# A change to a kernel

A Trainium2 kernel in raw Bass for eight cores. Each change is traced through the code before it is run; then its result is given, and at the end why.

## The inputs

From the reference program:

~~~python
kernel_name = 'mk_prb_d1_jaxref_1024_563fd7'
~~~

The reference program's inputs, by name, type and shape, before any split over the cores:

~~~text
L0_attn_x: float32 [8, 8192, 1024]
L0_attn_Wp: float32 [1024, 3072]
L0_attn_bp: float32 [3072]
L0_attn_Wu: float32 [1024, 1024]
L0_attn_bu: float32 [1024]
L0_attn_Wo: float32 [1024, 1024]
L0_attn_bo: float32 [1024]
L0_ffn_slot_init: float32 [64, 1024]
L0_ffn_w1: float32 [2048, 512]
L0_ffn_b1: float32 [512]
L0_ffn_w2: float32 [512, 64]
L0_ffn_b2: float32 [64]
L0_ffn_tau: float32 [1]
L0_ffn_Wih: float32 [3072, 1024]
L0_ffn_Whh: float32 [3072, 1024]
L0_ffn_bih: float32 [3072]
L0_ffn_bhh: float32 [3072]
L0_ffn_wq: float32 [1024, 256]
L0_ffn_bq: float32 [256]
L0_ffn_wk: float32 [1024, 256]
L0_ffn_bk: float32 [256]
L0_ffn_wv: float32 [1024, 1024]
L0_ffn_bv: float32 [1024]
L0_ffn_ln_g: float32 [1024]
L0_ffn_ln_b: float32 [1024]
L0_ffn_wvp: float32 [1024, 1024]
L0_ffn_bvp: float32 [1024]
L0_ffn_wo: float32 [1024, 1024]
L0_ffn_bo: float32 [1024]
~~~

## The kernel

This version passes the check below. Parts that the changes do not touch are left out, as marked.

~~~python
import numpy as np
import ml_dtypes
from contextlib import ExitStack
import concourse.bass as bass
import concourse.mybir as mybir
from concourse.bass_utils import run_bass_kernel_spmd
from concourse.hw_specs import get_activation_tables
def _act_set_idx(nc, funcs):
    for idx, fs in enumerate(get_activation_tables(nc.m.arch).values()):
        if all(f in fs for f in funcs):
            return idx
    raise ValueError(f"no activation table set contains {funcs}")
def _load_tab(eng, idx):
    return eng.add_instruction(mybir.InstLoadActFuncSet(
        name=eng.bass.get_next_instruction_name(),
        act_func_set_id=idx, ins=[], outs=[]))
F32 = mybir.dt.float32
BF16 = mybir.dt.bfloat16
AF = mybir.ActivationFunctionType
ALU = mybir.AluOpType
AX = mybir.AxisListType
T = 8192
TP = 512
NPH = T // TP
TPT = TP // 128
ND = 8
EPS = 1e-5
DQS = float(256 ** -0.5)
ORDER = [NPH - 2, NPH - 1] + list(range(NPH - 2))
NSPILL = NPH - 2
ROUTE = [max(10 + 6 * p, 8 * (p - 2) + 2) for p in range(NPH)]
NORM = {1: 3}
NORM.update((q, max(11 + 6 * (q - 2), 8 * (q - 3) + 4)) for q in range(2, NPH))
GH = (5, 7, 9)
NXB = 5
NYB = 5
BIAS_SEL = [((0, 6), 64), ((1, 7), 64), ((2, 8), 64), ((3, 9), 64),
            ((10,), 64), ((11,), 64),
            ((4,), 64), ((5,), 64),
            ((12,), 64), ((13,), 64),
            ((14, 16), 128), ((15, 17), 128)]
BIAS_ROWS = 18
CPACK = 64 + 128 + 57 + 64
BIAS_OFF = [sum(w for _, w in BIAS_SEL[:i]) for i in range(len(BIAS_SEL) + 1)]
SEMS = (
    ["ld_const", "ld_rows", "ld_w1t", "ld_w1s", "ld_w2", "ld_s0", "ld_bias"]
    + [f"ld_wp{j}" for j in range(ND)]
    + ["ld_x0", "ld_x1", "ld_xf0", "ld_xf1", "ld_xf2", "st_ys0", "st_ys1"]
    + [f"ld_cw{i}" for i in range(2)] + ["ld_xw0", "ld_xw1", "ld_tw", "ld_fw", "ld_wqk", "ld_wv",
                                         "ld_wvp", "ld_wo2", "ld_Wo"]
    + [f"ld_xo{i}" for i in range(NXB)] + [f"ld_ys{i}" for i in range(NYB)]
    + [f"st_o{i}" for i in range(NXB)]
    + ["pe_s0T", "pe_bh", "pe_xT", "pe_h", "pe_l", "pe_slot", "pe_aT", "pe_w", "pe_k", "pe_u",
       "pe_gh", "pe_den", "pe_siT", "pe_gi", "pe_snT", "pe_qk", "pe_sc", "pe_atT", "pe_v",
       "pe_c", "pe_st", "pe_yT", "pe_svT", "pe_svw", "pe_o"]
    + ["ve_pre", "ve_s0f", "ve_smf", "ve_biash", "ve_mom", "ve_xnf", "ve_l", "ve_max8",
       "ve_alpha", "ve_b", "ve_ys", "ve_gh", "ve_den", "ve_si", "ve_sif", "ve_rz", "ve_nin",
       "ve_snew", "ve_snf", "ve_scmax", "ve_attn", "ve_atT", "ve_y", "ve_yvar", "ve_y0",
       "ve_ylnf", "ve_svT", "ve_add"]
    + ["se_tau", "se_ln", "se_rs", "se_exps", "se_hf", "se_aT", "se_g", "se_s",
       "se_rz", "se_n", "se_qk", "se_scexp", "se_v", "se_yst", "se_yrst", "se_svw"]
)
def turns(p):
    return 64 * ((p - 2) // 3 + 1)
def w_bank(g):
    return g % 4
def sync_program(sy, t, sem):
    def load_x(p):
        for h in range(2):
            if p >= 1:
                sy.wait_ge(sem["se_ln"], 4 * (p - 1) + 2 * h + 2)
            sy.dma_start(out=t.x_sl[:, h, :, :],
                         in_=t.i_x[p * TP + h * 256:p * TP + (h + 1) * 256, :]
                         .rearrange("(n p) d -> p n d", p=128)).then_inc(sem[f"ld_x{h}"], 16)
    def transpose_xn(p):
        sy.wait_ge(sem["se_ln"], 4 * p + 4)
        if p >= 3:
            sy.wait_ge(sem["pe_u"], (p - 2) * ND)
            sy.wait_ge(sem["pe_h"], (p - 2) * 4)
        for i in range(TPT):
            sy.dma_start_transpose(out=t.xn_f[:, p % 3, :, i * 128:(i + 1) * 128],
                                   in_=t.xn_tm[:, p % 3, i, :]).then_inc(sem[f"ld_xf{p % 3}"], 16)
    load_x(0)
    sy.dma_start(out=t.cpack, in_=t.i_cpack).then_inc(sem["ld_const"], 16)
    sy.wait_ge(sem["ld_wp1"], 16)
    load_x(1)
    sy.dma_start(out=t.bias_s, in_=t.i_sel).then_inc(sem["ld_rows"], 16)
    sy.dma_start(out=t.s0_h[0:64, :], in_=t.i_slot[:, 0:512]).then_inc(sem["ld_rows"], 16)
    sy.dma_start(out=t.s0_h[64:128, :], in_=t.i_slot[:, 512:1024]).then_inc(sem["ld_rows"], 16)
    load_x(2)
    for J in range(NPH * ND):
        ph, j = divmod(J, ND)
        for q in range(2, NPH):
            if NORM[q] + 3 == J:
                transpose_xn(q)
                if q + 1 < NPH:
                    load_x(q + 1)
        if j == ND - 1 and ph < NSPILL:
            sy.wait_ge(sem["ve_ys"], ph * ND + ND)
            sy.dma_start(out=t.d_ys[ph], in_=t.ys[:, ph % 2, :, :]).then_inc(
                sem[f"st_ys{ph % 2}"], 16)
    def load_xo(n):
        q = ORDER[n]
        for h in range(2):
            sy.dma_start(out=t.xo[n % NXB][:, 2 * h:2 * h + 2, :],
                         in_=t.i_x[q * TP + h * 256:q * TP + (h + 1) * 256, :]
                         .rearrange("(n p) d -> p n d", p=128)).then_inc(
                sem[f"ld_xo{n % NXB}"], 16)
    def load_ys(n):
        sy.dma_start(out=t.yo[n % NYB], in_=t.d_ys[ORDER[n]]).then_inc(sem[f"ld_ys{n % NYB}"], 16)
    sy.wait_ge(sem["st_ys0"], 16 * (NSPILL // 2))
    sy.wait_ge(sem["st_ys1"], 16 * (NSPILL // 2))
    sy.wait_ge(sem["pe_v"], 1)
    load_xo(0)
    load_ys(4)
    sy.wait_ge(sem["pe_u"], NPH * ND)
    load_xo(1)
    sy.wait_ge(sem["pe_svT"], 1)
    load_ys(2)
    load_xo(2)
    load_ys(3)
    load_xo(3)
    sy.wait_ge(sem["pe_svw"], 1)
    load_xo(4)
    for n in range(5, NPH):
        sy.wait_ge(sem["pe_o"], (n - NYB) * TPT + TPT)
        load_ys(n)
        sy.wait_ge(sem[f"st_o{n % NXB}"], 64 * (n // NXB))
        load_xo(n)
    for i in range(NXB):
        sy.wait_ge(sem[f"st_o{i}"], 64 * len(range(i, NPH, NXB)))
def gpsimd_program(gp, t, sem):
    gp.dma_start(out=t.s0_bf[0:64, :], in_=t.i_slot[:, 0:512]).then_inc(sem["ld_s0"], 16)
    gp.dma_start(out=t.s0_bf[64:128, :], in_=t.i_slot[:, 512:1024]).then_inc(sem["ld_s0"], 16)
    gp.wait_ge(sem["ld_x0"], 16)
    for j in range(ND):
        if j >= 2:
            gp.wait_ge(sem[f"ld_wp{j - 2}"], 16)
        gp.dma_start(out=t.wp[:, j], in_=t.i_wp_pk[:, j * 3072:(j + 1) * 3072]).then_inc(
            sem[f"ld_wp{j}"], 16)
    gp.wait_ge(sem["ld_wp6"], 16)
    gp.dma_start(out=t.cw[:, 0], in_=t.i_w1s_pk.rearrange("p (k f) -> p k f", k=ND)).then_inc(
        sem["ld_w1s"], 16)
    gp.dma_start(out=t.w1t, in_=t.i_w1t_pk.rearrange("p (k f) -> p k f", k=ND)).then_inc(
        sem["ld_w1t"], 16)
    gp.dma_start(out=t.w2, in_=t.i_w2_pk.rearrange("p (k f) -> p k f", k=4)).then_inc(
        sem["ld_w2"], 16)
    gp.dma_start(out=t.bias_t[0:6, :], in_=t.i_bih.rearrange("(a b) -> a b", a=6)).then_inc(
        sem["ld_bias"], 16)
    gp.dma_start(out=t.bias_t[6:12, :], in_=t.i_bhh.rearrange("(a b) -> a b", a=6)).then_inc(
        sem["ld_bias"], 16)
    gp.dma_start(out=t.bias_t[12:14, :], in_=t.i_bv.rearrange("(a b) -> a b", a=2)).then_inc(
        sem["ld_bias"], 16)
    gp.dma_start(out=t.bias_t[14:16, :], in_=t.i_bo.rearrange("(a b) -> a b", a=2)).then_inc(
        sem["ld_bias"], 16)
    gp.dma_start(out=t.bias_t[16:18, :], in_=t.i_bof.rearrange("(a b) -> a b", a=2)).then_inc(
        sem["ld_bias"], 16)
    def jt(ap, i):
        return ap.rearrange("p (jt k f) -> p jt k f", jt=6, k=ND)[:, i]
    def pair(ap, i):
        for f in range(2):
            gp.dma_start(out=t.cw[:, f], in_=jt(ap, 2 * i + f)).then_inc(sem[f"ld_cw{f}"], 16)
    gp.wait_ge(sem["pe_bh"], 1)
    gp.wait_ge(sem["ld_xf0"], turns(3))
    pair(t.i_Whh_pk, 0)
    gp.wait_ge(sem["pe_gh"], 1)
    gp.wait_ge(sem["ld_xf1"], turns(7))
    pair(t.i_Whh_pk, 1)
    gp.wait_ge(sem["pe_gh"], 2)
    gp.wait_ge(sem["ld_xf0"], turns(9))
    pair(t.i_Whh_pk, 2)
    gp.wait_ge(sem["pe_gh"], 3)
    gp.wait_ge(sem["ld_xf1"], turns(10))
    pair(t.i_Wih_pk, 0)
    gp.wait_ge(sem["pe_slot"], 14)
    gp.wait_ge(sem["ld_xf2"], turns(14))
    gp.dma_start(out=t.tw, in_=jt(t.i_Wih_pk, 4)).then_inc(sem["ld_tw"], 16)
    gp.wait_ge(sem["se_ln"], NPH * 4)
    gp.wait_ge(sem["ld_xf0"], turns(15))
    for i in range(2):
        gp.dma_start(out=t.xw[:, i], in_=jt(t.i_Wih_pk, 2 + i)).then_inc(sem[f"ld_xw{i}"], 16)
    gp.wait_ge(sem["pe_h"], NPH * 4)
    gp.dma_start(out=t.wqk[:, :, 0:256], in_=t.i_wq_pk.rearrange("p (k f) -> p k f", k=ND)
                 ).then_inc(sem["ld_wqk"], 16)
    gp.dma_start(out=t.wqk[:, :, 256:512], in_=t.i_wk_pk.rearrange("p (k f) -> p k f", k=ND)
                 ).then_inc(sem["ld_wqk"], 16)
    gp.wait_ge(sem["pe_u"], 14 * ND)
    gp.dma_start(out=t.xn_f[:, 1], in_=jt(t.i_Wih_pk, 5)).then_inc(sem["ld_fw"], 16)
    wv = t.i_wv_pk.rearrange("p (k f c) -> p k f c", k=ND, f=2)
    gp.wait_ge(sem["pe_slot"], 15)
    gp.dma_start(out=t.wv[0], in_=wv[:, :, 0]).then_inc(sem["ld_wv"], 16)
    gp.wait_ge(sem["pe_slot"], NPH)
    gp.dma_start(out=t.wv[1], in_=wv[:, :, 1]).then_inc(sem["ld_wv"], 16)
    gp.wait_ge(sem["pe_gi"], 3)
    gp.dma_start(out=t.wvp, in_=t.i_wvp_pk.rearrange("p (k f) -> p k f", k=ND)).then_inc(
        sem["ld_wvp"], 16)
    gp.dma_start(out=t.wo2, in_=t.i_wo2_pk.rearrange("p (k f) -> p k f", k=ND)).then_inc(
        sem["ld_wo2"], 16)
    gp.wait_ge(sem["pe_u"], 15 * ND)
    gp.dma_start(out=t.Wo, in_=t.i_Wo_pk.rearrange("p (k f) -> p k f", k=ND)).then_inc(
        sem["ld_Wo"], 16)
def tensor_program(pe, t, sem):
    W, X, S = t.bank[0:4], t.bank[5:8], t.bank[4]
    Xb = [x.bitcast(BF16) for x in X]
    def xn_transposes(p, i):
        if 4 * p + i >= 2:
            pe.wait_ge(sem["ve_xnf"], 4 * p + i - 1)
        pe.wait_ge(sem["se_ln"], 4 * p + i + 1)
        for k in range(ND):
            mm = pe.transpose(Xb[i % 2][:, k * 128:(k + 1) * 128],
                              t.xn_tm[:, p, i, k * 128:(k + 1) * 128], t.ident)
        mm.then_inc(sem["pe_xT"], 1)
    def slot_init_T():
        pe.wait_ge(sem["ld_s0"], 32)
        for c in range(4):
            mm = pe.transpose(Xb[2][:, c * 128:(c + 1) * 128], t.s0_bf[:, c * 128:(c + 1) * 128],
                              t.ident)
        mm.then_inc(sem["pe_s0T"], 1)
    def slot_mean():
        pe.wait_ge(sem["ld_w1s"], 16)
        pe.wait_ge(sem["ve_smf"], 1)
        for jh in range(4):
            for k in range(ND):
                mm = pe.matmul(X[1][:, jh:jh + 1], t.cw[:, 0, k, jh * 128:(jh + 1) * 128],
                               t.sm_fb[:, k % 4, k // 4:k // 4 + 1], start=(k == 0),
                               stop=(k == ND - 1))
        mm.then_inc(sem["pe_bh"], 1)
    def slots(p):
        pe.wait_ge(sem["ve_alpha"], p + 1)
        for i in range(TPT):
            for f in range(2):
                mm = pe.matmul(S[f * 64:(f + 1) * 64, :], t.al_bf[:, i, :],
                               t.xn_tm[:, p % 3, i, f * 512:(f + 1) * 512],
                               start=(p == 0 and i == 0), stop=(p == NPH - 1 and i == TPT - 1))
        mm.then_inc(sem["pe_slot"], 1)
        pe.wait_ge(sem["se_hf"], p * 4 + 3)
        if p in GH:
            pe.wait_ge(sem["ve_gh"], GH.index(p) + 1)
        for a in range(2):
            mm = pe.transpose(Xb[1][:, a * 128:(a + 1) * 128],
                              t.al_bf[:, 2 * a:2 * a + 2, :].rearrange("p a s -> p (a s)"),
                              t.ident)
        mm.then_inc(sem["pe_aT"], 1)
    def xn_landed(p):
        if p < 2:
            pe.wait_ge(sem["ve_xnf"], 4 * p + 4)
        else:
            pe.wait_ge(sem[f"ld_xf{p % 3}"], turns(p))
    def hidden(p, jh):
        if jh == 0:
            if p == 0:
                pe.wait_ge(sem["ld_w1t"], 16)
                pe.wait_ge(sem["ve_s0f"], 1)
            else:
                pe.wait_ge(sem["se_hf"], p * 4)
            xn_landed(p)
        elif jh == 1:
            if p >= 1:
                pe.wait_ge(sem["ve_l"], p)
        elif jh == 2:
            if p == 0:
                pe.wait_ge(sem["ve_biash"], 1)
            else:
                pe.wait_ge(sem["se_aT"], p)
        else:
            pe.wait_ge(sem["se_hf"], p * 4 + 1)
        x = (2, 0, 1, 2)[jh]
        for k in range(ND):
            mm = pe.matmul(X[x], t.w1t[:, k, jh * 128:(jh + 1) * 128], t.xn_f[:, p % 3, k, :],
                           start=(k == 0), stop=(k == ND - 1))
        mm.then_inc(sem["pe_h"], 1)
    def logits(p):
        if p == 0:
            pe.wait_ge(sem["ld_w2"], 16)
        pe.wait_ge(sem["se_hf"], p * 4 + 4)
        for i in range(TPT):
            for kh in range(4):
                mm = pe.matmul(X[0][:, i * 64:(i + 1) * 64], t.h_f[:, kh, i * 128:(i + 1) * 128],
                               t.w2[:, kh, :], start=(kh == 0), stop=(kh == 3))
        mm.then_inc(sem["pe_l"], 1)
    def gate_group(ph, j, c):
        g = ph * 24 + 3 * j + c
        if ph == 0 and c == 0:
            pe.wait_ge(sem[f"ld_wp{j}"], 16)
        if j == 0 and c == 0:
            xn_landed(ph)
        if g >= 4:
            pe.wait_ge(sem[("se_g", "se_s", "ve_b")[(g - 4) % 3]], (g - 4) // 3 + 1)
        for k in range(ND):
            mm = pe.matmul(W[w_bank(g)], t.wp[:, j].rearrange("p (c k m) -> p c k m", c=3, k=ND)[:, c, k],
                           t.xn_f[:, ph % 3, k, :], start=(k == 0), stop=(k == ND - 1))
        mm.then_inc(sem[("pe_w", "pe_k", "pe_u")[c]], 1)
    def bias(ps, which, stop=True):
        rows, w = BIAS_SEL[which]
        return pe.matmul(ps, t.bias_s[:, BIAS_OFF[which]:BIAS_OFF[which] + w], t.bias_t,
                         start=False, stop=stop)
    def slot_hidden(gate):
        pe.wait_ge(sem["se_hf"], GH[gate] * 4 + 3)
        if gate == 0:
            pe.wait_ge(sem["ld_bias"], 16 * 5)
# ... lines 301 to 311 left out
    def st_den():
        pe.wait_ge(sem["ve_den"], 1)
        pe.wait_ge(sem["ve_l"], NPH)
        pe.matmul(X[0][:, 0:1], t.pair_m, t.den, start=True, stop=True).then_inc(sem["pe_den"], 1)
    def st_si_T():
        pe.wait_ge(sem["ve_si"], 1)
        for c in range(4):
            mm = pe.transpose(Xb[1][:, c * 128:(c + 1) * 128], t.tb[:, c * 128:(c + 1) * 128], t.ident)
        mm.then_inc(sem["pe_siT"], 1)
# ... lines 321 to 342 left out
    def st_snew_T():
        pe.wait_ge(sem["ve_snew"], 1)
        for c in range(4):
            mm = pe.transpose(Xb[0][:, c * 128:(c + 1) * 128], t.tb[:, c * 128:(c + 1) * 128], t.ident)
        mm.then_inc(sem["pe_snT"], 1)
    def st_qk():
        pe.wait_ge(sem["ve_snf"], 1)
        pe.wait_ge(sem["ld_wqk"], 32)
        for m in range(2):
            for dq in range(2):
                for k in range(ND):
                    mm = pe.matmul(X[1][:, m * 128 + dq * 64:m * 128 + (dq + 1) * 64],
                                   t.wqk[:, k, m * 256 + dq * 128:m * 256 + (dq + 1) * 128],
                                   t.snf[:, k % 4, (k // 4) * 64:(k // 4 + 1) * 64],
                                   start=(k == 0), stop=(k == ND - 1))
        mm.then_inc(sem["pe_qk"], 1)
    def st_scores():
        pe.wait_ge(sem["se_qk"], 1)
        for dq in range(2):
            mm = pe.matmul(X[2][0:64, 0:64], t.q_bf[:, dq, :], t.k_bf[:, dq, :],
                           start=(dq == 0), stop=(dq == 1))
        mm.then_inc(sem["pe_sc"], 1)
    def st_v():
        pe.wait_ge(sem["ld_wv"], 32)
        for k in range(ND):
            for f in range(2):
                pe.matmul(X[0][f * 64:(f + 1) * 64, :],
                          t.snf[:, k % 4, (k // 4) * 64:(k // 4 + 1) * 64],
                          t.wv[f][:, k, :], start=(k == 0), stop=False)
        for f in range(2):
            mm = bias(X[0][f * 64:(f + 1) * 64, :], 8 + f)
        mm.then_inc(sem["pe_v"], 1)
    def st_attn_T():
        pe.wait_ge(sem["ve_attn"], 1)
        pe.transpose(Xb[2][:, 0:64], t.attn[:, :, :].rearrange("p a s -> p (a s)"),
                     t.ident[0:64, 0:64]).then_inc(sem["pe_atT"], 1)
    def st_comm():
        pe.wait_ge(sem["ve_atT"], 1)
        pe.wait_ge(sem["se_v"], 1)
        pe.matmul(X[1][0:64, :], t.attnT[0:64, :], t.v_bf[0:64, :], start=True, stop=True)
        pe.matmul(X[2][64:128, :], t.attnT[64:128, :], t.v_bf[64:128, :],
                  start=True, stop=True).then_inc(sem["pe_c"], 1)
    def st_y_stats():
        pe.wait_ge(sem["se_yst"], 1)
        pe.matmul(X[0][:, 0:2], t.pair_m, t.yst, start=True, stop=True).then_inc(sem["pe_st"], 1)
    def st_y_T():
        pe.wait_ge(sem["ve_y0"], 1)
        for c in range(4):
            mm = pe.transpose(Xb[1][:, c * 128:(c + 1) * 128], t.tb[:, c * 128:(c + 1) * 128], t.ident)
        mm.then_inc(sem["pe_yT"], 1)
    def st_sv():
        pe.wait_ge(sem["ve_ylnf"], 1)
        pe.wait_ge(sem["ld_wvp"], 16)
        for f in range(ND):
            for k in range(ND):
                mm = pe.matmul(X[2][:, f * 64:(f + 1) * 64], t.wvp[:, k, f * 128:(f + 1) * 128],
                               t.fT[:, k % 4, (k // 4) * 64:(k // 4 + 1) * 64],
                               start=(k == 0), stop=(k == ND - 1))
        mm.then_inc(sem["pe_svT"], 1)
    def st_svw():
        pe.wait_ge(sem["ve_svT"], 1)
        pe.wait_ge(sem["ld_wo2"], 16)
        for f in range(2):
            for k in range(ND):
                pe.matmul(X[1 + f], t.svT[:, k, :], t.wo2[:, k, f * 512:(f + 1) * 512],
                          start=(k == 0), stop=False)
            mm = bias(X[1 + f], 10 + f)
        mm.then_inc(sem["pe_svw"], 1)
# ... lines 411 to 456 left out
                    elif g == 3:
                        st_v()
                    elif g == 8:
                        st_attn_T()
                    elif g == 10:
                        st_comm()
                    elif g == 14:
                        st_y_stats()
                    elif g == 20:
                        st_y_T()
                    elif g == 23:
                        st_sv()
    def out_ys(n, i):
        if n == 0 and i == 0:
            pe.wait_ge(sem["ld_Wo"], 16)
            pe.wait_ge(sem["se_s"], NPH * ND)
        if n == 0 and i == 1:
            pe.wait_ge(sem["ve_b"], NPH * ND)
        if n == 0 and i == 3:
            pe.wait_ge(sem["se_svw"], 1)
        if n == 1 and i == 0:
            pe.wait_ge(sem["ve_ys"], NPH * ND)
        if n >= 2 and i == 0:
            pe.wait_ge(sem[f"ld_ys{n % NYB}"], 16 * len(range(n % NYB if n % NYB >= 2 else n % NYB + NYB,
                                                              n + 1, NYB)))
        if n >= 1:
            pe.wait_ge(sem["ve_add"], (n - 1) * TPT + i + 1)
        for k in range(ND):
            for f in range(2):
                pe.matmul(t.bank[2 * i + f], t.yo[n % NYB][:, k, i * 128:(i + 1) * 128],
                          t.Wo[:, k, f * 512:(f + 1) * 512], start=(k == 0), stop=False)
    def out_slots(n, a):
        q = ORDER[n]
        for f in range(2):
            for b in range(2):
                mm = pe.matmul(t.bank[4 * a + 2 * b + f],
                               t.alT[b * 64:(b + 1) * 64, (2 * q + a) * 128:(2 * q + a + 1) * 128],
                               t.svw[b * 64:(b + 1) * 64, f * 512:(f + 1) * 512],
                               start=False, stop=True)
                if f == 1:
                    mm.then_inc(sem["pe_o"], 1)
    for n in range(NPH):
        out_ys(n, 0)
        out_ys(n, 1)
        if n == 0:
            st_svw()
            out_ys(n, 2)
            pe.wait_ge(sem["se_svw"], 1)
        out_slots(n, 0)
        if n > 0:
            out_ys(n, 2)
        out_ys(n, 3)
        out_slots(n, 1)
def vector_program(ve, t, sem):
    W, X, S = t.bank[0:4], t.bank[5:8], t.bank[4]
    Xb = [x.bitcast(BF16) for x in X]
    def stats(q, i):
        ve.wait_ge(sem[f"ld_x{i // 2}"], 16 * (q + 1))
        for c in range(2):
            ve.bn_stats(t.bn[:, i, c, :], t.x_sl[:, i // 2, i % 2, c * 512:(c + 1) * 512])
        ve.drain()
        ve.bn_aggr(t.mv[:, i, :], t.bn[:, i, :, :].rearrange("p c s -> p (c s)"))
    def moments(q, i0, i1):
        if q >= 1:
            ve.wait_ge(sem["se_rs"], q + 1)
        ve.drain()
        ve.tensor_scalar(t.nm[:, i0:i1], t.mv[:, i0:i1, 0], -1.0, None, ALU.mult)
        ve.tensor_scalar(t.vv[:, i0:i1], t.mv[:, i0:i1, 1], EPS, None, ALU.add).then_inc(
            sem["ve_mom"], 1)
    def xn_feature(p, i):
        ve.wait_ge(sem["pe_xT"], 4 * p + i + 1)
        ve.tensor_copy(t.xn_f[:, p, :, i * 128:(i + 1) * 128],
                       Xb[i % 2].rearrange("p (k n) -> p k n", k=ND)).then_inc(sem["ve_xnf"], 1)
    def constants():
        ve.wait_ge(sem["se_tau"], 1)
        ve.wait_ge(sem["ld_const"], 16)
        ve.tensor_scalar(t.invc, t.invc, 0.1, None, ALU.add)
        ve.tensor_scalar(t.bpk2, t.bpk2, -2.0, None, ALU.mult)
        ve.tensor_scalar(t.bq_c, t.bq_c, DQS, None, ALU.mult)
        ve.drain()
        ve.reciprocal(t.invc, t.invc)
        ve.drain()
        ve.tensor_scalar(t.b2_b, t.b2_b, t.invc, None, ALU.mult).then_inc(sem["ve_pre"], 1)
    def slot_mean():
        ve.wait_ge(sem["pe_s0T"], 1)
        ve.tensor_copy(t.s0f.rearrange("p c s -> p (c s)"), Xb[2][:, 0:512]).then_inc(
            sem["ve_s0f"], 1)
        ve.drain()
        ve.reduce_sum(t.sm_f, t.s0f.rearrange("p c (h s) -> p c h s", h=2), axis=AX.X)
        ve.drain()
        ve.tensor_scalar(t.sm_fb, t.sm_f, 1.0 / 64.0, None, ALU.mult).then_inc(sem["ve_smf"], 1)
    def hidden_bias():
        ve.wait_ge(sem["pe_bh"], 1)
        ve.tensor_add(t.bias_h, X[1][:, 0:4], t.b1_c).then_inc(sem["ve_biash"], 1)
    def top8(p):
        ve.wait_ge(sem["pe_l"], p + 1)
        ve.scalar_tensor_tensor(t.l_sb, X[0][:, 0:TPT * 64].rearrange("p (i s) -> p i s", i=TPT),
                                t.invc, t.b2_b[:, None, :].to_broadcast([128, TPT, 64]),
                                ALU.mult, ALU.add).then_inc(sem["ve_l"], 1)
        ve.drain()
        for i in range(TPT):
            ve.max(out=t.m18[:, i, :], in_=t.l_sb[:, i, :])
        ve.drain()
        ve.tensor_scalar(t.m1n, t.m18[:, :, 0], -1.0, None, ALU.mult).then_inc(sem["ve_max8"], 1)
    def alpha(p):
        ve.wait_ge(sem["se_exps"], p + 1)
        if p >= 1:
            ve.wait_ge(sem["pe_aT"], p)
        for i in range(TPT):
            ve.scalar_tensor_tensor(t.e_al[:, i, :], t.l_sb[:, i, :], t.m18[:, i, 7:8],
                                    t.e_al[:, i, :], ALU.is_ge, ALU.mult)
        ve.drain()
        ve.reduce_sum(t.alns, t.e_al, axis=AX.X)
        ve.drain()
        ve.reciprocal(t.alns, t.alns)
        ve.drain()
        for i in range(TPT):
            al = ve.tensor_scalar(t.al_bf[:, i, :], t.e_al[:, i, :], t.alns[:, i:i + 1], None,
                                  ALU.mult)
        al.then_inc(sem["ve_alpha"], 1)
    def recurrence(ph, j):
        g = ph * 24 + 3 * j + 2
        ve.wait_ge(sem["se_s"], ph * ND + j + 1)
        ve.drain()
        ve.scalar_tensor_tensor(t.a_sb, t.g_sb[:, j % 2, :], -2.0, t.s2_sb[:, j % 2, :],
                                ALU.mult, ALU.mult)
        ve.wait_ge(sem["pe_u"], ph * ND + j + 1)
        ve.scalar_tensor_tensor(t.b_sb, W[w_bank(g)], t.bu_c[:, j:j + 1], t.g_sb[:, j % 2, :],
                                ALU.add, ALU.mult).then_inc(sem["ve_b"], 1)
        ve.drain()
        ve.tensor_scalar(t.a_sb, t.a_sb, 1.0, None, ALU.add)
        if j == 0 and 2 <= ph and ph - 2 < NSPILL:
            ve.wait_ge(sem[f"st_ys{ph % 2}"], 16 * (ph // 2))
        ve.drain()
        ve.tensor_tensor_scan(t.ys[:, ph % 2, j, :], t.a_sb, t.b_sb,
                              0.0 if ph == 0 else t.ys[:, (ph - 1) % 2, j, TP - 1:TP],
                              ALU.mult, ALU.add).then_inc(sem["ve_ys"], 1)
    def gh_copy(gate):
        ve.wait_ge(sem["pe_gh"], gate + 1)
        ve.tensor_copy(t.gh[:, gate, :], X[1]).then_inc(sem["ve_gh"], 1)
    def st_den():
        ve.wait_ge(sem["se_aT"], NPH)
        ve.reduce_sum(t.den, t.den_p, axis=AX.X).then_inc(sem["ve_den"], 1)
    def st_si():
        ve.wait_ge(sem["pe_den"], 1)
        ve.tensor_scalar(t.den_r, X[0][:, 0:1], 1e-8, None, ALU.add)
        ve.drain()
        ve.reciprocal(t.den_r, t.den_r)
        ve.wait_ge(sem["pe_slot"], NPH)
        ve.drain()
        ve.tensor_scalar(t.tb, S, t.den_r, None, ALU.mult).then_inc(sem["ve_si"], 1)
    def st_si_f():
        ve.wait_ge(sem["pe_siT"], 1)
        ve.tensor_copy(t.fT.rearrange("p c s -> p (c s)"), Xb[1][:, 0:512]).then_inc(
            sem["ve_sif"], 1)
    def st_rz(gate):
        ve.wait_ge(sem["pe_gi"], gate + 1)
        ve.tensor_add(t.rz[:, gate, :], X[gate], t.gh[:, gate, :]).then_inc(sem["ve_rz"], 1)
    def st_n():
        ve.wait_ge(sem["se_rz"], 1)
        ve.tensor_mul(t.rz[:, 0, :], t.rz[:, 0, :], t.gh[:, 2, :])
        ve.wait_ge(sem["pe_gi"], 3)
        ve.drain()
        ve.tensor_add(t.rz[:, 0, :], t.rz[:, 0, :], X[2]).then_inc(sem["ve_nin"], 1)
    def st_snew():
        ve.wait_ge(sem["se_n"], 1)
        ve.wait_ge(sem["ld_rows"], 16 * 3)
        ve.tensor_sub(t.snew, t.s0_h, t.n_g)
        ve.drain()
        ve.tensor_mul(t.snew, t.snew, t.rz[:, 1, :])
        ve.drain()
        ve.tensor_add(t.snew, t.snew, t.n_g)
        ve.drain()
        ve.tensor_copy(t.tb, t.snew).then_inc(sem["ve_snew"], 1)
    def st_snew_f():
        ve.wait_ge(sem["pe_snT"], 1)
        ve.tensor_copy(t.snf.rearrange("p c s -> p (c s)"), Xb[0][:, 0:512]).then_inc(
            sem["ve_snf"], 1)
    def st_max():
        ve.wait_ge(sem["pe_sc"], 1)
        ve.reduce_max(t.scm, X[2][0:64, 0:64], axis=AX.X)
        ve.drain()
        ve.tensor_scalar(t.scm, t.scm, -1.0, None, ALU.mult).then_inc(sem["ve_scmax"], 1)
    def st_attn():
        ve.wait_ge(sem["se_scexp"], 1)
        ve.reciprocal(t.scs, t.scs)
        ve.drain()
        ve.tensor_scalar(t.attn[:, 0, :], t.sc, t.scs, None, ALU.mult)
        ve.tensor_scalar(t.attn[:, 1, :], t.sc, t.scs, None, ALU.mult).then_inc(sem["ve_attn"], 1)
    def st_attn_T():
        ve.wait_ge(sem["pe_atT"], 1)
        ve.tensor_copy(t.attnT, Xb[2][:, 0:64]).then_inc(sem["ve_atT"], 1)
    def st_y():
        ve.wait_ge(sem["pe_c"], 1)
        ve.tensor_add(t.snew[0:64, :], X[1][0:64, :], t.snew[0:64, :])
        ve.tensor_add(t.snew[64:128, :], X[2][64:128, :], t.snew[64:128, :]).then_inc(
            sem["ve_y"], 1)
    def st_var():
        ve.wait_ge(sem["pe_st"], 1)
        ve.tensor_scalar(t.ymu, X[0][:, 0:1], 1.0 / 1024.0, None, ALU.mult)
        ve.tensor_scalar(t.yvar, X[0][:, 1:2], 1.0 / 1024.0, EPS, ALU.mult, ALU.add)
        ve.drain()
        ve.tensor_mul(t.ytmp, t.ymu, t.ymu)
        ve.drain()
        ve.tensor_sub(t.yvar, t.yvar, t.ytmp).then_inc(sem["ve_yvar"], 1)
    def st_y0():
        ve.wait_ge(sem["se_yrst"], 1)
        ve.scalar_tensor_tensor(t.ymu, t.ymu, -1.0, t.yrst, ALU.mult, ALU.mult)
        ve.drain()
        ve.tensor_scalar(t.tb, t.snew, t.yrst, t.ymu, ALU.mult, ALU.add).then_inc(sem["ve_y0"], 1)
    def st_y_f():
        ve.wait_ge(sem["pe_yT"], 1)
        for k in range(ND):
            c, h = k % 4, k // 4
            yl = ve.tensor_scalar(t.fT[:, c, h * 64:(h + 1) * 64],
                                  Xb[1][:, c * 128 + h * 64:c * 128 + (h + 1) * 64],
                                  t.lng_c[:, k:k + 1], t.lnb_c[:, k:k + 1], ALU.mult, ALU.add)
        yl.then_inc(sem["ve_ylnf"], 1)
    def st_sv():
        ve.wait_ge(sem["pe_svT"], 1)
        for f in range(ND):
            for d in range(2):
                sv = ve.tensor_scalar(t.svT[:, f, d * 64:(d + 1) * 64],
                                      X[2][:, f * 64:(f + 1) * 64], t.bvp_c[:, f:f + 1], None,
                                      ALU.add)
        sv.then_inc(sem["ve_svT"], 1)
    for h in range(2):
        stats(0, 2 * h)
        stats(0, 2 * h + 1)
        moments(0, 2 * h, 2 * h + 2)
    constants()
    for i in range(TPT):
        xn_feature(0, i)
    for ph in range(NPH):
        for j in range(ND):
            J = ph * ND + j
            if J == 7:
                xn_feature(1, 2)
                xn_feature(1, 3)
            recurrence(ph, j)
            if J == 0:
                slot_mean()
            if J == 6:
                xn_feature(1, 0)
                xn_feature(1, 1)
            if J == 8:
                hidden_bias()
            if J - 2 in ROUTE:
                top8(ROUTE.index(J - 2))
            if J - 4 in ROUTE:
                alpha(ROUTE.index(J - 4))
                if ROUTE.index(J - 4) in GH:
                    gh_copy(GH.index(ROUTE.index(J - 4)))
            for q in range(1, NPH):
                if NORM[q] == J:
                    stats(q, 0)
                    stats(q, 1)
                elif NORM[q] + 1 == J:
                    stats(q, 2)
                    stats(q, 3)
                    moments(q, 0, TPT)
            if ph == NPH - 2:
                if j == 0:
                    st_den()
                elif j == 1:
                    st_si()
                elif j == 2:
                    st_si_f()
                elif j == 4:
                    st_rz(0)
                    st_rz(1)
                elif j == 5:
                    st_n()
                    st_snew()
                elif j == 6:
                    st_snew_f()
            if ph == NPH - 1:
                if j == 0:
                    st_max()
                elif j == 1:
                    st_attn()
                elif j == 2:
                    st_attn_T()
                elif j == 3:
                    st_y()
                elif j == 4:
                    st_var()
                elif j == 5:
                    st_y0()
                elif j == 6:
                    st_y_f()
                elif j == 7:
                    st_sv()
    for n in range(NPH):
        for i in range(TPT):
            if i == 0:
                ve.wait_ge(sem[f"ld_xo{n % NXB}"], 32 * (n // NXB + 1))
            ve.wait_ge(sem["pe_o"], n * TPT + i + 1)
            ve.tensor_add(t.xo[n % NXB][:, i, :], t.pair[i], t.xo[n % NXB][:, i, :]).then_inc(
                sem["ve_add"], 1)
def scalar_program(se, t, sem, cfg):
    TAB_LNEXP, TAB_SIG, TAB_GELU = cfg["tab_lnexp"], cfg["tab_sig"], cfg["tab_gelu"]
    W, X, S = t.bank[0:4], t.bank[5:8], t.bank[4]
    Xb = [x.bitcast(BF16) for x in X]
    def rstd(q, i0, i1):
        se.wait_ge(sem["ve_mom"], q + 2 if q >= 1 else i1 // 2)
        if q >= 1:
            se.drain()
        se.activation(t.lv[:, i0:i1], t.vv[:, i0:i1], AF.Ln)
        se.drain()
        se.activation(t.sr[:, i0:i1], t.lv[:, i0:i1], AF.Exp, scale=-0.5)
        se.drain()
        for i in range(i0, i1):
            rs = se.activation(t.smrn[:, i:i + 1], t.nm[:, i:i + 1], AF.Identity,
                               scale=t.sr[:, i:i + 1])
        rs.then_inc(sem["se_rs"], 1)
    def normalize(q, i0, i1):
        if q >= 3:
            se.wait_ge(sem["pe_slot"], q - 2)
        se.drain()
        for i in range(i0, i1):
            se.activation(t.xn_tm[:, q % 3, i, :], t.x_sl[:, i // 2, i % 2, :], AF.Identity,
                          bias=t.smrn[:, i:i + 1], scale=t.sr[:, i:i + 1]).then_inc(
                sem["se_ln"], 1)
    def exps(p):
        se.wait_ge(sem["ve_max8"], p + 1)
        if p >= 1:
            se.wait_ge(sem["ve_alpha"], p)
        for i in range(TPT):
            ex = se.activation(t.e_al[:, i, :], t.l_sb[:, i, :], AF.Exp, bias=t.m1n[:, i:i + 1])
        ex.then_inc(sem["se_exps"], 1)
    def gelu(p):
        _load_tab(se, TAB_GELU)
        for jh, x in enumerate((2, 0, 1, 2)):
            se.wait_ge(sem["pe_h"], p * 4 + jh + 1)
            if jh == 0:
                if p == 0:
                    se.wait_ge(sem["ve_biash"], 1)
                else:
                    se.wait_ge(sem["pe_l"], p)
            se.activation(t.h_f[:, jh, :], X[x], AF.Gelu, bias=t.bias_h[:, jh:jh + 1]).then_inc(
                sem["se_hf"], 1)
        _load_tab(se, TAB_SIG)
    def alpha_T(p):
        se.wait_ge(sem["pe_aT"], p + 1)
        se.activation(t.alT[:, 2 * p * 128:(2 * p + 2) * 128], Xb[1][:, 0:256], AF.Identity,
                      accum_out=t.den_p[:, p:p + 1]).then_inc(sem["se_aT"], 1)
    def gates(ph, j):
        g = ph * 24 + 3 * j
        if g == 0:
            se.wait_ge(sem["ve_pre"], 1)
        se.wait_ge(sem["pe_w"], ph * ND + j + 1)
        if g >= 6:
            se.wait_ge(sem["ve_b"], ph * ND + j - 1)
        se.activation(t.g_sb[:, j % 2, :], W[w_bank(g)], AF.Sigmoid, bias=t.bpw[:, j:j + 1]
                      ).then_inc(sem["se_g"], 1)
        se.wait_ge(sem["pe_k"], ph * ND + j + 1)
        se.activation(t.s2_sb[:, j % 2, :], W[w_bank(g + 1)], AF.Sigmoid,
                      bias=t.bpk2[:, j:j + 1], scale=-2.0).then_inc(sem["se_s"], 1)
    def st_rz():
        se.wait_ge(sem["ve_rz"], 2)
        se.activation(t.rz[:, :, :], t.rz[:, :, :], AF.Sigmoid).then_inc(sem["se_rz"], 1)
    def st_n():
        se.wait_ge(sem["ve_nin"], 1)
        se.activation(t.n_g, t.rz[:, 0, :], AF.Tanh).then_inc(sem["se_n"], 1)
    def st_qk():
        se.wait_ge(sem["pe_qk"], 1)
        for dq in range(2):
            se.activation(t.q_bf[:, dq, :], X[1][:, dq * 64:(dq + 1) * 64], AF.Identity,
                          bias=t.bq_c[:, dq:dq + 1], scale=DQS)
            kk = se.activation(t.k_bf[:, dq, :], X[1][:, 128 + dq * 64:128 + (dq + 1) * 64],
                               AF.Identity, bias=t.bk_c[:, dq:dq + 1])
        kk.then_inc(sem["se_qk"], 1)
    def st_exp():
        se.wait_ge(sem["ve_scmax"], 1)
        _load_tab(se, TAB_LNEXP)
        se.activation(t.sc, X[2][0:64, 0:64], AF.Exp, bias=t.scm, accum_out=t.scs).then_inc(
            sem["se_scexp"], 1)
        _load_tab(se, TAB_SIG)
    def st_v():
        se.wait_ge(sem["pe_v"], 1)
        se.activation(t.v_bf, X[0], AF.Identity).then_inc(sem["se_v"], 1)
    def st_y_stats():
        se.wait_ge(sem["ve_y"], 1)
        se.activation(t.dump, t.snew, AF.Identity, accum_out=t.yst[:, 0:1])
        se.drain()
        se.activation(t.dump, t.snew, AF.Square, accum_out=t.yst[:, 1:2]).then_inc(
            sem["se_yst"], 1)
    def st_y_rstd():
        se.wait_ge(sem["ve_yvar"], 1)
        _load_tab(se, TAB_LNEXP)
        se.activation(t.ytmp, t.yvar, AF.Ln)
        se.drain()
        se.activation(t.yrst, t.ytmp, AF.Exp, scale=-0.5).then_inc(sem["se_yrst"], 1)
        _load_tab(se, TAB_SIG)
    def st_svw():
        se.wait_ge(sem["pe_svw"], 1)
        se.activation(t.svw[:, 0:512], X[1], AF.Identity)
        se.activation(t.svw[:, 512:1024], X[2], AF.Identity).then_inc(sem["se_svw"], 1)
    _load_tab(se, TAB_LNEXP)
    for h in range(2):
        rstd(0, 2 * h, 2 * h + 2)
        normalize(0, 2 * h, 2 * h + 2)
    _load_tab(se, TAB_SIG)
    se.wait_ge(sem["ld_const"], 16)
    se.activation(t.invc, t.tau_b, AF.Abs).then_inc(sem["se_tau"], 1)
    for ph in range(NPH):
        for j in range(ND):
            J = ph * ND + j
            gates(ph, j)
            if J - 6 in ROUTE:
                alpha_T(ROUTE.index(J - 6))
            if J - 1 in ROUTE:
                gelu(ROUTE.index(J - 1))
            new_exps = J - 4 in ROUTE
            new_rstd = [q for q in NORM if NORM[q] + 2 == J]
            if new_exps or new_rstd:
                _load_tab(se, TAB_LNEXP)
                if new_exps:
                    exps(ROUTE.index(J - 4))
                for q in new_rstd:
                    rstd(q, 0, TPT)
                _load_tab(se, TAB_SIG)
            for q in range(1, NPH):
                if NORM[q] + 3 == J:
                    normalize(q, 0, TPT)
            if ph == NPH - 2:
                if j == 5:
                    st_rz()
                    st_n()
            if ph == NPH - 1:
                if j == 0:
                    st_qk()
                elif j == 1:
                    st_exp()
                    st_v()
                elif j == 4:
                    st_y_stats()
                elif j == 5:
                    st_y_rstd()
    st_svw()
    for n in range(NPH):
        for i in range(TPT):
            se.wait_ge(sem["ve_add"], n * TPT + i + 1)
            se.dma_start(out=t.o_out[ORDER[n] * TP + i * 128:ORDER[n] * TP + (i + 1) * 128, :],
                         in_=t.xo[n % NXB][:, i, :]).then_inc(sem[f"st_o{n % NXB}"], 16)
class Tensors:
    pass
def build_nc():
    nc = bass.Bass("TRN2", target_bir_lowering=False)
    cfg = {
        "tab_lnexp": _act_set_idx(nc, {AF.Ln, AF.Exp, AF.Identity, AF.Square}),
        "tab_sig": _act_set_idx(nc, {AF.Sigmoid, AF.Tanh, AF.Identity, AF.Square, AF.Abs}),
        "tab_gelu": _act_set_idx(nc, {AF.Gelu, AF.Identity}),
    }
    t = Tensors()
    def din(name, shape, dtype=F32):
        return nc.dram_tensor(name, shape, dtype, kind="ExternalInput").ap()
    t.i_x = din("x", [T, 1024])
    t.i_wp_pk = din("wp_pk", [128, ND * 3072])
    t.i_Wo_pk = din("Wo_pk", [128, 8 * 1024])
    t.i_bo = din("bo", [1024])
    t.i_slot = din("slot_init", [64, 1024])
    t.i_w1s_pk = din("w1s_pk", [128, 8 * 512])
    t.i_w1t_pk = din("w1t_pk", [128, 8 * 512])
    t.i_w2_pk = din("w2_pk", [128, 4 * 64])
    t.i_Wih_pk = din("Wih_pk", [128, 6 * 8 * 512])
    t.i_Whh_pk = din("Whh_pk", [128, 6 * 8 * 512])
    t.i_bih = din("bih", [3072])
    t.i_bhh = din("bhh", [3072])
    t.i_wq_pk = din("wq_pk", [128, 8 * 256])
    t.i_wk_pk = din("wk_pk", [128, 8 * 256])
    t.i_wv_pk = din("wv_pk", [128, 8 * 1024])
    t.i_bv = din("bv", [1024])
    t.i_wvp_pk = din("wvp_pk", [128, 8 * 1024])
    t.i_wo2_pk = din("wo2_pk", [128, 8 * 1024])
    t.i_bof = din("bof", [1024])
    t.i_cpack = din("cpack", [128, CPACK])
    t.i_sel = din("bias_sel", [BIAS_ROWS, BIAS_OFF[-1]], BF16)
    t.o_out = nc.dram_tensor("out", [T, 1024], F32, kind="ExternalOutput").ap()
    d_ys = nc.dram_tensor("ys_out", [NSPILL, 128, ND, TP], BF16, kind="Internal").ap()
    t.d_ys = [d_ys[i] for i in range(NSPILL)]
    size = {F32: 4, BF16: 2}
    place = {"next": 16512}
    def at(name, shape, dtype, offset):
        return nc.alloc_sbuf_tensor_at("sb_" + name, shape, dtype, offset=offset)
    def region(nbytes):
        off = place["next"]
        place["next"] = off + (nbytes + 31) // 32 * 32
        return off
    def new(name, shape, dtype):
        n = size[dtype]
        for s in shape[1:]:
            n *= s
        return at(name, shape, dtype, region(n))
# ... lines 952 to 960 left out
    t.wqk = at("wqk", [128, ND, 512], BF16, r_w1t)
    t.xn_tm = at("xn_tm", [128, 3, TPT, 1024], BF16, r_tm)
    t.tw = at("tw", [128, ND, 512], BF16, r_tm + 8192)[:]
    t.wv = [at("wv0", [128, ND, 512], BF16, r_tm + 16384)[:],
            at("wv1", [128, ND, 512], BF16, r_tm)[:]]
    t.x_sl = at("x_sl", [128, 2, 2, 1024], F32, r_xr)
    t.xw = at("xw", [128, 2, ND, 512], BF16, r_xr)
    t.wo2 = at("wo2", [128, ND, 1024], BF16, r_xr)[:]
# ... lines 969 to 1015 left out
    def col(name, n, p=128):
        used[0] += n
        return cols[0:p, used[0] - n:used[0]]
# ... lines 1019 to 1040 left out
    t.alns = col("alns", TPT)
    t.sr = col("sr", TPT)
    t.smrn = col("smrn", TPT)
    t.den = col("den", 1)
    t.den_r = col("den_r", 1)
# ... lines 1046 to 1055 left out
    with ExitStack() as ctx:
        ps = [ctx.enter_context(nc.psum_tensor(f"ps{i}", [128, 1024], F32)) for i in range(4)]
        t.pair = [p[:, :] for p in ps]
        t.bank = [ps[b // 2][:, (b % 2) * 512:(b % 2 + 1) * 512] for b in range(8)]
        sem = {name: ctx.enter_context(nc.semaphore(name)) for name in SEMS}
        with nc.Block() as block:
            @block.sync
            def _(eng):
                sync_program(eng, t, sem)
            @block.gpsimd
            def _(eng):
                gpsimd_program(eng, t, sem)
            @block.tensor
            def _(eng):
                tensor_program(eng, t, sem)
            @block.vector
            def _(eng):
                vector_program(eng, t, sem)
            @block.scalar
            def _(eng):
                scalar_program(eng, t, sem, cfg)
    return nc
def make_in_maps(inputs, n_cores=8):
    x = np.ascontiguousarray(np.asarray(inputs["L0_attn_x"], dtype=np.float32))
    def f32(v):
        return np.ascontiguousarray(np.asarray(inputs[v], np.float32))
    def pk(a, k):
        return np.ascontiguousarray(
            a.reshape(k, 128, -1).transpose(1, 0, 2).reshape(128, -1))
    def cpk(a, k):
        return np.ascontiguousarray(a.reshape(k, 128).T)
    def jtpk(a):
        return np.ascontiguousarray(
            a.reshape(8, 128, 6, 512).transpose(1, 2, 0, 3).reshape(128, -1))
# ... lines 1090 to 1098 left out
    words = [np.eye(128, dtype=ml_dtypes.bfloat16).view(np.float32),
             np.tile(np.eye(64, dtype=np.float32), (2, 2)),
# ... lines 1101 to 1127 left out
def kernel(**inputs):
    nc = build_nc()
    res = run_bass_kernel_spmd(nc, make_in_maps(inputs), core_ids=list(range(8)))
    out = np.stack([r["out"] for r in res.results], axis=0)
    return out.astype(np.float32)
~~~

## The check

Each version is built for the chip and then run in the instruction-level simulator with its race detector on. The run must end, and the outputs must be finite and agree with the reference within bounds. A version can fail by a data race, a semaphore race, a deadlock, NaN or inf, wrong values, a read of memory that it has not written, or a refusal by the build. The simulator fills memory that was never written with NaN and refuses most reads of bytes that still belong to an earlier tile. The race detector takes semaphore waits and drains, with what follows from them, as order. Queue order serves between TensorE's matmuls and transposes, except in the row-tile case below; on another engine it does not order a compute instruction's write after an earlier compute instruction's read, whatever the distance. It also counts as data races, when nothing orders them, two engines on one PSUM bank and 32-partition quadrant, reads included; two matmuls from different row tiles of one tiling mode into one bank and quadrant; and two Pool instructions in which different Q7 cores both read or both write the same 16 partitions, the cores being counted from each operand's start partition. A wait on an engine's compute instruction covers its earlier compute instructions. Most reads of SBUF or PSUM bytes last written under another tensor's name are refused, padding included.

## Change 1, to the kernel above

~~~diff
--- before.py
+++ after.py
@@ -57,7 +57,7 @@
        "ve_alpha", "ve_b", "ve_ys", "ve_gh", "ve_den", "ve_si", "ve_sif", "ve_rz", "ve_nin",
        "ve_snew", "ve_snf", "ve_scmax", "ve_attn", "ve_atT", "ve_y", "ve_yvar", "ve_y0",
        "ve_ylnf", "ve_svT", "ve_add"]
-    + ["se_tau", "se_ln", "se_rs", "se_exps", "se_hf", "se_aT", "se_g", "se_s",
+    + ["se_tau", "xn_done", "se_rs", "se_exps", "se_hf", "se_aT", "se_g", "se_s",
        "se_rz", "se_n", "se_qk", "se_scexp", "se_v", "se_yst", "se_yrst", "se_svw"]
 )
 def turns(p):
@@ -68,12 +68,12 @@
     def load_x(p):
         for h in range(2):
             if p >= 1:
-                sy.wait_ge(sem["se_ln"], 4 * (p - 1) + 2 * h + 2)
+                sy.wait_ge(sem["xn_done"], 4 * (p - 1) + 2 * h + 2)
             sy.dma_start(out=t.x_sl[:, h, :, :],
                          in_=t.i_x[p * TP + h * 256:p * TP + (h + 1) * 256, :]
                          .rearrange("(n p) d -> p n d", p=128)).then_inc(sem[f"ld_x{h}"], 16)
     def transpose_xn(p):
-        sy.wait_ge(sem["se_ln"], 4 * p + 4)
+        sy.wait_ge(sem["xn_done"], 4 * p + 4)
         if p >= 3:
             sy.wait_ge(sem["pe_u"], (p - 2) * ND)
             sy.wait_ge(sem["pe_h"], (p - 2) * 4)
@@ -175,7 +175,7 @@
     gp.wait_ge(sem["pe_slot"], 14)
     gp.wait_ge(sem["ld_xf2"], turns(14))
     gp.dma_start(out=t.tw, in_=jt(t.i_Wih_pk, 4)).then_inc(sem["ld_tw"], 16)
-    gp.wait_ge(sem["se_ln"], NPH * 4)
+    gp.wait_ge(sem["xn_done"], NPH * 4)
     gp.wait_ge(sem["ld_xf0"], turns(15))
     for i in range(2):
         gp.dma_start(out=t.xw[:, i], in_=jt(t.i_Wih_pk, 2 + i)).then_inc(sem[f"ld_xw{i}"], 16)
@@ -205,7 +205,7 @@
     def xn_transposes(p, i):
         if 4 * p + i >= 2:
             pe.wait_ge(sem["ve_xnf"], 4 * p + i - 1)
-        pe.wait_ge(sem["se_ln"], 4 * p + i + 1)
+        pe.wait_ge(sem["xn_done"], 4 * p + i + 1)
         for k in range(ND):
             mm = pe.transpose(Xb[i % 2][:, k * 128:(k + 1) * 128],
                               t.xn_tm[:, p, i, k * 128:(k + 1) * 128], t.ident)
@@ -523,6 +523,14 @@
         ve.tensor_scalar(t.nm[:, i0:i1], t.mv[:, i0:i1, 0], -1.0, None, ALU.mult)
         ve.tensor_scalar(t.vv[:, i0:i1], t.mv[:, i0:i1, 1], EPS, None, ALU.add).then_inc(
             sem["ve_mom"], 1)
+    def normalize(q):
+        ve.wait_ge(sem["se_rs"], q + 2)
+        if q >= 3:
+            ve.wait_ge(sem["pe_slot"], q - 2)
+        for i in range(TPT):
+            ve.tensor_scalar(t.xn_tm[:, q % 3, i, :], t.x_sl[:, i // 2, i % 2, :],
+                             t.sr[:, i:i + 1], t.smrn[:, i:i + 1], ALU.mult, ALU.add).then_inc(
+                sem["xn_done"], 1)
     def xn_feature(p, i):
         ve.wait_ge(sem["pe_xT"], 4 * p + i + 1)
         ve.tensor_copy(t.xn_f[:, p, :, i * 128:(i + 1) * 128],
@@ -696,9 +704,6 @@
             recurrence(ph, j)
             if J == 0:
                 slot_mean()
-            if J == 6:
-                xn_feature(1, 0)
-                xn_feature(1, 1)
             if J == 8:
                 hidden_bias()
             if J - 2 in ROUTE:
@@ -711,10 +716,15 @@
                 if NORM[q] == J:
                     stats(q, 0)
                     stats(q, 1)
+                elif NORM[q] + 3 == J:
+                    normalize(q)
                 elif NORM[q] + 1 == J:
                     stats(q, 2)
                     stats(q, 3)
                     moments(q, 0, TPT)
+            if J == 6:
+                xn_feature(1, 0)
+                xn_feature(1, 1)
             if ph == NPH - 2:
                 if j == 0:
                     st_den()
@@ -761,6 +771,7 @@
     def rstd(q, i0, i1):
         se.wait_ge(sem["ve_mom"], q + 2 if q >= 1 else i1 // 2)
         if q >= 1:
+            se.wait_ge(sem["xn_done"], 4 * q)
             se.drain()
         se.activation(t.lv[:, i0:i1], t.vv[:, i0:i1], AF.Ln)
         se.drain()
@@ -770,14 +781,12 @@
             rs = se.activation(t.smrn[:, i:i + 1], t.nm[:, i:i + 1], AF.Identity,
                                scale=t.sr[:, i:i + 1])
         rs.then_inc(sem["se_rs"], 1)
-    def normalize(q, i0, i1):
-        if q >= 3:
-            se.wait_ge(sem["pe_slot"], q - 2)
+    def normalize_first(i0, i1):
         se.drain()
         for i in range(i0, i1):
-            se.activation(t.xn_tm[:, q % 3, i, :], t.x_sl[:, i // 2, i % 2, :], AF.Identity,
+            se.activation(t.xn_tm[:, 0, i, :], t.x_sl[:, i // 2, i % 2, :], AF.Identity,
                           bias=t.smrn[:, i:i + 1], scale=t.sr[:, i:i + 1]).then_inc(
-                sem["se_ln"], 1)
+                sem["xn_done"], 1)
     def exps(p):
         se.wait_ge(sem["ve_max8"], p + 1)
         if p >= 1:
@@ -856,7 +865,7 @@
     _load_tab(se, TAB_LNEXP)
     for h in range(2):
         rstd(0, 2 * h, 2 * h + 2)
-        normalize(0, 2 * h, 2 * h + 2)
+        normalize_first(2 * h, 2 * h + 2)
     _load_tab(se, TAB_SIG)
     se.wait_ge(sem["ld_const"], 16)
     se.activation(t.invc, t.tau_b, AF.Abs).then_inc(sem["se_tau"], 1)
@@ -877,9 +886,6 @@
                 for q in new_rstd:
                     rstd(q, 0, TPT)
                 _load_tab(se, TAB_SIG)
-            for q in range(1, NPH):
-                if NORM[q] + 3 == J:
-                    normalize(q, 0, TPT)
             if ph == NPH - 2:
                 if j == 5:
                     st_rz()
~~~

### Trace

1. Hunks in order.
- SEMS: `se_ln` becomes `xn_done`.
- Sync, GpSimd and TensorE waits are renamed with the same thresholds: `load_x` (x_sl), `transpose_xn` (xn_tm), the xw load, `xn_transposes`.
- VectorE gains `normalize(q)`: it reads x_sl, sr and smrn, writes xn_tm[q % 3], and increments `xn_done` four times.
- VectorE main loop: `normalize(q)` is called at J = NORM[q]+3, and `xn_feature(1,0)` and `(1,1)` move below it.
- ScalarE `rstd`: a wait on `xn_done` >= 4*q for q >= 1.
- ScalarE `normalize` shrinks to `normalize_first` for phase 0, slot 0; its calls for q >= 1 and their `pe_slot` wait go.

2. Names. Every printed use of `se_ln` is replaced. The left-out stretches of tensor_program could hold another, which would fail while the program is written; slot_hidden and st_gi are partly left out and nothing is guessed about them.

3. Can different increments meet a wait on `xn_done`? ScalarE gives counts 1 to 4 in `normalize_first`. VectorE's first increment is in `normalize(1)`, behind `ve.wait_ge(sem["se_rs"], q + 2)` = 3. `se_rs` gets 1 and 2 from the two `rstd(0, ..)` calls and 3 from `rstd(1, 0, TPT)`. That call first does `se.wait_ge(sem["xn_done"], 4 * q)` = 4, so all four ScalarE increments have landed before VectorE may add a fifth. From then on only VectorE adds, up to 4 + 15*4 = 64, which equals `NPH * 4` in the xw wait. Each threshold is met by one fixed increment.

4. Legality of the new operation. `ve.tensor_scalar(xn_tm, x_sl, sr, smrn, mult, add)` has one SBUF tensor and two `[128,1]` pointer scalars starting at partition 0. The Trainium skill's VectorE page asks two pointer scalars to share a dtype. Both come from `col(...)`, slices of one tensor `cols`, so they do. There are not two SBUF tensor inputs, so the cross-quadrant hang does not arise. The value x*sr + (-mean*sr) is what the Identity activation computed.

5. Inputs of `normalize`. Are sr and smrn complete at the `se_rs` wait? The increment sits on the last smrn activation, and a wait covers that engine's earlier instructions, so sr's Exp and smrn 0 to 2 are included. x_sl for phase q: VectorE already waited `ld_x0` and `ld_x1` >= 16*(q+1) in `stats(q, ..)`. No VectorE instruction wrote these bytes, so no drain is missing.

6. Can sr and smrn be rewritten under the VectorE read? `rstd(q)` writes them after `xn_done` >= 4q, which is the end of `normalize(q-1)`: q=1 gives 4, q=8 gives 32, q=15 gives 60. ScalarE's own earlier reads are followed by `se.drain()`. In phase 0 the second `rstd` writes columns 2:4 while the first normalize reads 0:2. vv and nm are guarded by `moments` waiting `se_rs` >= q+1. All of these buffers are covered.

7. x_sl reuse. `load_x(p)`, half h, waits 4(p-1)+2h+2. For p=2 these are 6 and 8: `normalize(1)` tiles 0 and 1 read half 0, tiles 2 and 3 half 1. VectorE increments in that order, and a wait on them covers its earlier stats too. For xw over x_sl, 64 covers `normalize(15)`. ScalarE's reads in phase 0 precede count 4. That aliasing is ordered.

8. xn_tm reuse. `normalize(q)` for q >= 3 waits `pe_slot` >= q-2, that is `slots(q-3)`, the PE reader of slot q % 3. Is the transposing DMA of phase q-3 also finished? `slots(p)` waits `ve_alpha` p+1, which follows `logits(p)`, then `se_hf`, then `hidden(p, 0)`, whose `xn_landed(p)` waits for `ld_xf` at `turns(p)`, the full cumulative count. For phases 0 and 1 the readers are PE transposes, earlier on the same queue. The write at q=3 over ScalarE's slot 0 follows the same chain. q=1 and q=2 touch their slots for the first time. tw and wv wait `pe_slot` 14, 15 and 16, after the last readers of slots 1, 2 and 0, so no old write can follow them.

9. Deadlock, first trip. NORM[1]=3. VectorE J=4 runs `moments(1)`, needing `se_rs` 2. ScalarE J=5 runs `gates(0,5)`, needing `ve_b` 4, then `rstd(1)`, needing `ve_mom` 3 and `xn_done` 4. VectorE J=6 runs `recurrence(0,6)`, which needs `se_s` 7; ScalarE issues that after `rstd(1)`. `normalize(1)` then finds `se_rs` 3 and produces 5 to 8. `xn_feature(1,0)` now comes after it in the text. Had it stayed above, VectorE would have waited for `pe_xT`, which needs a count VectorE had not yet produced; the move removes that cycle.

10. One further question on that trip: where does PE issue `xn_transposes(1, ..)`? The call is left out. Before the change the count came after `gates(0,6)`; now it also follows `recurrence(0,6)`, hence `pe_u` 7. A transpose placed between groups 19 and 20 would stall for ever; one after group 20 would not. The printed lines show no such placement, so this remains a residual risk and not a finding.

11. Deadlock, middle and last. NORM is 11, 17, 23 up to 53 at q=9, then 60, 68 up to 100 at q=15; spacing is at least 6. So `rstd(q)` at NORM[q]+2 follows `normalize(q-1)` at NORM[q-1]+3. For `pe_slot`: `alpha_T(q-3)` runs on ScalarE at ROUTE[q-3]+6 and implies `slots(q-3)`. At q=3 that is J=16 against 20, at q=9 52 against 56, at q=15 88 against 103. `recurrence` at the later J has already waited on `gates` beyond it. The `pe_slot` wait cannot hold VectorE in a cycle.

12. Consumers. Phase q gates start at J=8q: 16 against `normalize(2)` at 14, 120 against 103. `hidden(15)` at about J=106 is after 103 too. Sync's transposes at J=NORM[q]+3 precede spills VectorE needs later: the `st_ys` wait at phase ph concerns the spill at 8(ph-2)+7, by which VectorE has finished every earlier normalize.

13. Removed ScalarE block. Its `pe_slot` wait went with the xn_tm write. The other ScalarE writes keep their own waits: h_f by `pe_l`, e_al by `ve_alpha`, g_sb by `ve_b`, alT by `pe_aT`. The new code touches no PSUM, so bank order is unchanged apart from the delayed `xn_feature` reads, which PE still awaits through `ve_xnf`.

14. Weighing. No printed line yields a fault. The riskiest new access is VectorE reading sr and smrn while ScalarE prepares the next phase, closed by `se.wait_ge(sem["xn_done"], 4 * q)`, which also orders the two incrementers. What could still go wrong is the unseen place of the phase 1 transposes. The forecast is a pass.

Verdict before the run: it passes the check (chance of passing: 85 in 100).

### Result

The version passed the check. It also gave the right result on a Trainium2 chip.

## Why change 1 passed

A near version deadlocked:

~~~text
DeadlockException: Deadlock detected!
simulate(): machine quiescent with 5 timeline(s) still parked — deadlock:
  Core 0: PE waits for DVE, DVE waits for PE.
  Core 0: PE is stuck at I-688 (EventSemaphore, just before kernel.py:210): xn_done (Sem202) is 4 and must be >= 5. DVE I-6759 (TensorScalarPtr, kernel.py:531) would add 1, but comes 5 instructions after I-6754, where DVE is stuck; 59 more instructions would add to it.
  Core 0: DVE is stuck at I-6754 (EventSemaphore, just before kernel.py:536): pe_xT (Sem150) is 4 and must be >= 5. PE I-696 (Matmult, kernel.py:210) would add 1, but comes 8 instructions after I-688, where PE is stuck; 3 more instructions would add to it.
[cut]
~~~

From that version to this one:

~~~diff
--- before.py
+++ after.py
@@ -705,7 +705,4 @@
             if J == 0:
                 slot_mean()
-            if J == 6:
-                xn_feature(1, 0)
-                xn_feature(1, 1)
             if J == 8:
                 hidden_bias()
@@ -726,4 +723,7 @@
                     stats(q, 3)
                     moments(q, 0, TPT)
+            if J == 6:
+                xn_feature(1, 0)
+                xn_feature(1, 1)
             if ph == NPH - 2:
                 if j == 0:
~~~

The place that could most easily have broken is phase 1 on VectorE at J = 6. Before the change ScalarE normalized, so VectorE could wait for the transposes while ScalarE raised the count. Now `normalize(1)` and `xn_feature(1, 0)` share one VectorE program, and the first must precede the second.

The circular dependency is in the code. `xn_feature(1, 0)` waits `pe_xT` >= 4*1+0+1 = 5. That increment follows `pe.wait_ge(sem["xn_done"], 4 * p + i + 1)`, which is also 5. ScalarE supplies only 4, and the fifth comes from `normalize(1)`. The Trainium skill calls VectorE's queue strict FIFO, so an instruction behind a blocked wait cannot feed it.

The message names this pair: PE stuck at `xn_done` 4, DVE at `pe_xT` 4, the missing TensorScalarPtr 5 instructions after DVE's stop. Its 1 + 59 outstanding increments are the 15*4 that VectorE owes.

The only differing lines move `if J == 6:` below the loop calling `normalize(q)` (NORM[1]+3 = 6), so the count reaches 8 first. For later phases `transpose_xn` on the sync queue does the transposing, so VectorE does not wait for them there.

`se.wait_ge(sem["xn_done"], 4 * q)` in `rstd` orders ScalarE's four increments before VectorE's and protects `sr` and `smrn`; the `ve_mom` wait beside it, met by `moments(q)` after `normalize(q-1)` in VectorE's program, covers those reads too, and no run without the line is shown.

The trace in hindsight. Step 9 decided it: it walked J = 4, 5 and 6 and named the very cycle that the near version's message prints. The recounts hold: `pe_xT` 5, `xn_done` 4 to 64, NORM 53, 60 and 100, alpha_T at 16, 52 and 88.

Step 10 rested on the left-out call of `xn_transposes`; the pass settles that no PE stall follows from its place. Step 2's doubt about an unseen `se_ln` is settled too, since the program was written and ran. Steps 3 and 6 closed the semaphore race and the `sr` reuse with the printed wait in `rstd`.

To carry over. When a producer moves onto the engine that also waits for that producer's downstream result, check that in that engine's program every producing increment stands before the wait that depends on it.
